# Rebalancing engine work in the fused cross-attention and MoE kernel: splits of later K/Q projections, evacuation and normalisation of the last head groups, order of an early weight split, and Tensor-engine start-up waits

A Trainium2 kernel in raw Bass, reviewed for correctness before it was run.

## The reference

~~~python
import numpy as np
import jax
import jax.numpy as jnp
def _softmax(x, axis=-1):
    return jax.nn.softmax(x, axis=axis)
def _gelu(x):
    return jax.nn.gelu(x, approximate=True)
def _silu(x):
    return jax.nn.silu(x)
def _sigmoid(x):
    return jax.nn.sigmoid(x)
def _layernorm(x, axis=-1, eps=1e-05):
    m = jnp.mean(x, axis=axis, keepdims=True)
    v = jnp.var(x, axis=axis, keepdims=True)
    return (x - m) / jnp.sqrt(v + eps)
def _scatter_add(tgt, idx, src, axis=0):
    return tgt.at[idx].add(src)
def _segment_sum(src, seg, n):
    return jax.ops.segment_sum(src, seg, n)
kernel_name = 'mk_xattn_ffn_d1_seqx_r4_ca4cc9'
def setup_inputs(seed: int=0):
    np.random.seed(seed)
    _w = jnp.asarray
    def _rec_inputs():
        import jax
        import jax.numpy as jnp
        _rk = jax.random.key(seed)
        x = -0.0002928 + 1 * jax.random.normal(jax.random.fold_in(_rk, 1), (2, 512, 256), jnp.float32)
        _lenS = 512 - jax.random.randint(jax.random.fold_in(_rk, 7), (2,), 0, max(1, 512 // 4) + 1, jnp.int32)
        _lenS2 = 1024 - jax.random.randint(jax.random.fold_in(_rk, 8), (2,), 0, max(1, 1024 // 4) + 1, jnp.int32)
        _ctx_1024P = jax.random.normal(jax.random.fold_in(_rk, 11), (2, 16, 256), jnp.float32)
        _ctx_1024c = jax.random.dirichlet(jax.random.fold_in(_rk, 511), 0.3 * jnp.ones((16,), jnp.float32), (2, 1024))
        _ctx_1024t = jnp.einsum('bsk,bkd->bsd', _ctx_1024c, _ctx_1024P)
        _ctx_1024t = _ctx_1024t * jax.lax.rsqrt(jnp.mean(jnp.square(_ctx_1024t)) + 1e-12) * 0.953939
        ctx_1024 = -1.39393e-06 + 0.999914 * (_ctx_1024t + 0.3 * jax.random.normal(jax.random.fold_in(_rk, 611), (2, 1024, 256), jnp.float32))
        return (x, ctx_1024)
    x, ctx_1024 = _rec_inputs()
    def _L0_xattn_setup():
        import jax, jax.numpy as jnp
        import numpy as np
        D_EMB = 256
        N_HEAD = 16
        D_K = D_EMB // N_HEAD
        def _heads(x):
            B, S, _ = x.shape
            return x.reshape(B, S, N_HEAD, D_K).transpose(0, 2, 1, 3)
        key = jax.random.key(seed)
        ks = jax.random.split(key, 11)
        B, S = (2, 512)
        s = 1.0 / np.sqrt(D_EMB)
        inp = {'Q': jax.random.normal(ks[0], (B, S, D_EMB), jnp.float32), 'K': jax.random.normal(ks[1], (B, S, D_EMB), jnp.float32), 'V': jax.random.normal(ks[2], (B, S, D_EMB), jnp.float32), 'W_Q': jax.random.normal(ks[3], (D_EMB, D_EMB), jnp.float32) * s, 'b_Q': jax.random.normal(ks[4], (D_EMB,), jnp.float32) * s, 'W_K': jax.random.normal(ks[5], (D_EMB, D_EMB), jnp.float32) * s, 'b_K': jax.random.normal(ks[6], (D_EMB,), jnp.float32) * s, 'W_V': jax.random.normal(ks[7], (D_EMB, D_EMB), jnp.float32) * s, 'b_V': jax.random.normal(ks[8], (D_EMB,), jnp.float32) * s, 'W_O': jax.random.normal(ks[9], (D_EMB, D_EMB), jnp.float32) * s, 'b_O': jax.random.normal(ks[10], (D_EMB,), jnp.float32) * s}
        return inp
    _L0_xattn_all = _L0_xattn_setup()
    _L0_xattn_in = {k: v for k, v in _L0_xattn_all.items() if k in ('W_Q', 'b_Q', 'W_K', 'b_K', 'W_V', 'b_V', 'W_O', 'b_O')}
    del _L0_xattn_all
    def _L0_ffn_setup():
        import jax, jax.numpy as jnp
        import numpy as np
        D_MODEL = 256
        H_SHARED = 512
        H_ROUTED = 256
        N_EXPERTS = 8
        TOP_K = 2
        key = jax.random.key(seed)
        ks = jax.random.split(key, 8)
        B, T = (2, 512)
        sc_d = 1.0 / np.sqrt(D_MODEL)
        sc_hs = 1.0 / np.sqrt(H_SHARED)
        sc_hr = 1.0 / np.sqrt(H_ROUTED)
        return {'x': jax.random.normal(ks[0], (B, T, D_MODEL), dtype=jnp.float32), 'router_w': jax.random.normal(ks[1], (N_EXPERTS, D_MODEL), dtype=jnp.float32) * sc_d, 'router_bias': jnp.zeros((N_EXPERTS,), dtype=jnp.float32), 'sw1': jax.random.normal(ks[2], (D_MODEL, H_SHARED), dtype=jnp.float32) * sc_d, 'sw3': jax.random.normal(ks[3], (D_MODEL, H_SHARED), dtype=jnp.float32) * sc_d, 'sw2': jax.random.normal(ks[4], (H_SHARED, D_MODEL), dtype=jnp.float32) * sc_hs, 'ew1': jax.random.normal(ks[5], (N_EXPERTS, D_MODEL, H_ROUTED), dtype=jnp.float32) * sc_d, 'ew2': jax.random.normal(ks[6], (N_EXPERTS, H_ROUTED, D_MODEL), dtype=jnp.float32) * sc_hr}
    _L0_ffn_all = _L0_ffn_setup()
    _L0_ffn_in = {k: v for k, v in _L0_ffn_all.items() if k in ('router_w', 'router_bias', 'sw1', 'sw3', 'sw2', 'ew1', 'ew2')}
    del _L0_ffn_all
    return {'x': x, 'ctx_1024': ctx_1024, 'L0_xattn_W_Q': _L0_xattn_in['W_Q'], 'L0_xattn_b_Q': _L0_xattn_in['b_Q'], 'L0_xattn_W_K': _L0_xattn_in['W_K'], 'L0_xattn_b_K': _L0_xattn_in['b_K'], 'L0_xattn_W_V': _L0_xattn_in['W_V'], 'L0_xattn_b_V': _L0_xattn_in['b_V'], 'L0_xattn_W_O': _L0_xattn_in['W_O'], 'L0_xattn_b_O': _L0_xattn_in['b_O'], 'L0_ffn_router_w': _L0_ffn_in['router_w'], 'L0_ffn_router_bias': _L0_ffn_in['router_bias'], 'L0_ffn_sw1': _L0_ffn_in['sw1'], 'L0_ffn_sw3': _L0_ffn_in['sw3'], 'L0_ffn_sw2': _L0_ffn_in['sw2'], 'L0_ffn_ew1': _L0_ffn_in['ew1'], 'L0_ffn_ew2': _L0_ffn_in['ew2']}
def reference(x, ctx_1024, L0_xattn_W_Q, L0_xattn_b_Q, L0_xattn_W_K, L0_xattn_b_K, L0_xattn_W_V, L0_xattn_b_V, L0_xattn_W_O, L0_xattn_b_O, L0_ffn_router_w, L0_ffn_router_bias, L0_ffn_sw1, L0_ffn_sw3, L0_ffn_sw2, L0_ffn_ew1, L0_ffn_ew2):
    import jax
    import jax.numpy as jnp
    def _L0_xattn_ref(Q, K, V, W_Q, b_Q, W_K, b_K, W_V, b_V, W_O, b_O):
        import jax, jax.numpy as jnp
        import numpy as np
        D_EMB = 256
        N_HEAD = 16
        D_K = D_EMB // N_HEAD
        def _heads(x):
            B, S, _ = x.shape
            return x.reshape(B, S, N_HEAD, D_K).transpose(0, 2, 1, 3)
        q = _heads(Q @ W_Q.T + b_Q)
        k = _heads(K @ W_K.T + b_K)
        v = _heads(V @ W_V.T + b_V)
        scale = 1.0 / jnp.sqrt(jnp.asarray(D_K, q.dtype))
        scores = jnp.einsum('bhqd,bhkd->bhqk', q, k) * scale
        probs = jax.nn.softmax(scores, axis=-1)
        attn = jnp.einsum('bhqk,bhkd->bhqd', probs, v)
        B, H, S, d = attn.shape
        attn = attn.transpose(0, 2, 1, 3).reshape(B, S, H * d)
        return attn @ W_O.T + b_O
    def _L0_ffn_ref(x, router_w, router_bias, sw1, sw3, sw2, ew1, ew2):
        import jax, jax.numpy as jnp
        import numpy as np
        D_MODEL = 256
        H_SHARED = 512
        H_ROUTED = 256
        N_EXPERTS = 8
        TOP_K = 2
        B, T, C = x.shape
        xf = x.reshape(-1, C)
        shared_out = jax.nn.silu(xf @ sw1) * (xf @ sw3) @ sw2
        s = jax.nn.sigmoid((xf @ router_w.T).astype(jnp.float32))
        sel_scores = s + router_bias.astype(jnp.float32)
        _, topk_idx = jax.lax.top_k(sel_scores, TOP_K)
        s_sel = jnp.take_along_axis(s, topk_idx, axis=1)
        denom = s_sel.sum(axis=1, keepdims=True)
        gates = jnp.where(denom > 1e-09, s_sel / (denom + 1e-09), 1.0 / TOP_K).astype(x.dtype)
        one_hot = jax.nn.one_hot(topk_idx, N_EXPERTS, dtype=x.dtype)
        comb = jnp.einsum('nke,nk->ne', one_hot, gates)
        h = jax.nn.gelu(jnp.einsum('nd,edh->neh', xf, ew1), approximate=False)
        y = jnp.einsum('neh,ehd->ned', h, ew2)
        routed_out = jnp.einsum('ned,ne->nd', y, comb)
        return (shared_out + routed_out).reshape(B, T, C)
    x = x + _L0_xattn_ref(_layernorm(x, axis=-1), ctx_1024, ctx_1024, L0_xattn_W_Q, L0_xattn_b_Q, L0_xattn_W_K, L0_xattn_b_K, L0_xattn_W_V, L0_xattn_b_V, L0_xattn_W_O, L0_xattn_b_O)
    x = x + _L0_ffn_ref(_layernorm(x, axis=-1), L0_ffn_router_w, L0_ffn_router_bias, L0_ffn_sw1, L0_ffn_sw3, L0_ffn_sw2, L0_ffn_ew1, L0_ffn_ew2)
    return x
_drawn_inputs = setup_inputs
def setup_inputs(seed=0):
    import zlib
    import numpy as np
    out = dict(_drawn_inputs(seed))
    spreads = {'L0_ffn_router_bias': (0.0, 0.1)}
    factors = {}
    for name, (base, spread) in spreads.items():
        noise = np.random.default_rng([zlib.crc32(name.encode()), seed]).standard_normal(out[name].shape)
        drawn = base * np.exp(spread * noise) if base else spread * noise
        out[name] = jnp.asarray(drawn.astype(out[name].dtype))
    for name, factor in factors.items():
        out[name] = (out[name] * factor).astype(out[name].dtype)
    return out
~~~

## The kernel before

This version passed the check below.

Parts that the change does not touch are left out, as marked.

~~~python
from contextlib import ExitStack
import concourse.bass as bass
from concourse import mybir
F32 = mybir.dt.float32
F32R = mybir.dt.float32r
BF16 = mybir.dt.bfloat16
ALU = mybir.AluOpType
ACT = mybir.ActivationFunctionType
AX = mybir.AxisListType
P = 128
B, S, T, D = 2, 512, 1024, 256
NH, DK = 16, 16
NE, HS = 8, 512
N = 512
KT = D // P
GH = 4
NG = B * NH // GH
HG = NH // GH
QT = S // P
KP = T // P // 2
UG = GH * KP
NU = NG * UG
H_LEAD = 6
LEAD = 22
TERMS = 6
KROWS = TERMS * DK
EPS = 1e-5
BF16_ONES = 1.0 + 2.0 ** -9 - 2.0 ** -16
SLOTS = 3
PR = 8
HR = 7
EW = 6
def xattn_ffn(nc, x, ctxT, wqT, wkT, wvT, woP, smalls, bias_rows, sw1, sw3, sw2, ew1, ew2, out):
    splits = [("w", 0), ("c", 0, 0), ("c", 0, 1), ("w", 1), ("w", 2), ("c", 1, 0), ("c", 1, 1)]
    jobs = [("T", 0, 0, 0), ("T", 0, 1, 0), ("K", 0, 0, 0), ("K", 0, 0, 1), ("Q", 0, 0, 0),
            ("K", 0, 1, 0), ("K", 0, 1, 1), ("Q", 0, 1, 0)] + [("V", 0, i, 0) for i in range(4)]
    jobs += [("T", 1, 0, 0), ("T", 1, 1, 0)]
    for m in range(2):
        jobs += [("K", 1, m, 0), ("K", 1, m, 1), ("Q", 1, m, 0)]
    jobs += [("B", 0, 0, 0)] + [("V", 1, i, 0) for i in range(4)]
    NJ = len(jobs)
    LAST_KQ = jobs.index(("Q", 1, 1, 0))
    POOL_MID = 9
    kq_jobs = [j for j in jobs if j[0] in "KQ"]
    kq_of = {j: c for c, j in enumerate(kq_jobs)}
    def job_frees(i, upto):
        return sum(1 for n in range(upto) if n % 4 == i)
    def around_unit(n):
        todo = []
        m = n + LEAD
        if m < NU:
            todo += [("max", m)]
        if n % 2 == 1 and n >= 5:
            q = n // 4 - 1
            if q < NU // 4:
                todo += [("pv", q, (n % 4) // 2)]
        if n % UG == 11 and n // UG + 1 < NG:
            todo += [("negmax", n // UG + 1)]
        g, r = n // UG - 1, n % UG
        if 0 <= g < NG:
            if r == 3:
                todo += [("evac", g)]
            if r == 5:
                todo += [("recip", g)]
            if g < NG - 1:
                if r == 9:
                    todo += [("sums", g)]
                if r == 10:
                    todo += [("norm", g)]
                if r == 14 and g % HG == HG - 1:
                    todo += [("oproj_part", g // HG), ("oproj", g // HG)]
        i = n - NU + H_LEAD
        if 0 <= i < H_LEAD:
            todo += [("h_part", i // 4, i % 4 // KT, i % KT)]
        r = n - 6 * UG
        if 1 <= r <= 4:
            todo += [("stats2", 0, r - 1)]
        if r == 5:
            todo += [("var2", 0)]
        if r == 6:
            todo += [("rstd2", 0)]
        if r == 11:
            todo += [("norm2", 0)]
        if r == 14:
            todo += [("xpose2", 0)]
        if 16 <= r <= 19:
            todo += [("logits", 0, r - 16)]
        if r == 22:
            todo += [("router", 0)]
        return todo
    steps = [("stats", 0), ("split", 0), ("rstd", 0), ("split", 1), ("norm1", 0), ("split", 2), ("split", 3)]
    steps += [("job", 0), ("job", 1), ("job", 2), ("mid", 0), ("mid", 1), ("split", 4), ("job", 3), ("mid", 2), ("job", 4)]
    steps += [("mid", 3), ("mid", 4), ("stats", 1), ("job", 5), ("rstd", 1), ("job", 6), ("mid", 5)]
    steps += [("norm1", 1), ("ones", 0), ("job", 7), ("split", 5), ("mid", 6), ("split", 6), ("mid", 7), ("ones", 1)]
    m = 0
    for n in range(8, NJ):
        steps.append(("job", n))
        if n == 13:
            steps.append(("wo",))
        for _ in range(min(2 if n >= 10 else 0, UG - m)):
            steps.append(("max", m))
            m += 1
        if n > 8 and n != LAST_KQ + 1:
            steps.append(("mid", n - 1))
        if n == LAST_KQ:
            steps += [("mid", n)] + [("max", i) for i in range(m, UG)] + [("negmax", 0)]
            m = UG
        if n > LAST_KQ:
            steps.append(("max", m))
            m += 1
    steps += [("mid", NJ - 1), ("clear",), ("ones", 2)] + [("max", i) for i in range(m, LEAD)]
    for n in range(NU + 6):
        if n < NU:
            steps.append(("unit", n))
        steps += around_unit(n)
    pairs = [(tb, k) for tb in range(2) for k in range(4 + NE)]
    steps += [("h_part", i // 4, i % 4 // KT, i % KT) for i in range(H_LEAD, 14)]
    steps += [("h", 0), ("h", 1), ("sums", NG - 1), ("norm", NG - 1)]
    steps += [("oproj_part", 1)] + [("h_part", 3, 1, kt) for kt in range(KT)]
    steps += [("h", 2), ("h", 3), ("oproj", 1)]
    for p in range(4, len(pairs)):
        tb, k = pairs[p]
        if p == 6:
            steps += [("stats2", 1, t) for t in range(4)]
        if p == 7:
            steps += [("var2", 1), ("rstd2", 1)]
# ... lines 127 to 141 left out
    steps.append(("y", 2 * (NE + 1) - 1))
    ring_at = {}
    for st in steps:
        if st[0] in ("max", "negmax", "sums", "oproj_part", "xpose2", "y"):
            ring_at[st] = len(ring_at)
        if st[0] == "logits" and st[2] == 0:
            ring_at[("router", st[1])] = len(ring_at)
        if st[0] == "oproj_part":
            ring_at[("oproj", st[1])] = ring_at.pop(st)
        if st[0] == "h_part" and st[1] < 2 and st[2:] == (0, 0):
            ring_at[("h", st[1])] = len(ring_at)
    def y_of_entry(i):
        tb, k = i // (4 + 2 * NE), i % (4 + 2 * NE)
# ... lines 155 to 158 left out
    NSW = 6
    NCH = NSW + 2 * 2 * NE
    sw_src = [sw1[0:P, :], sw1[P:D, :], sw3[0:P, :], sw3[P:D, :],
              sw2[0:2 * P, :].rearrange("(k p) n -> p k n", p=P), sw2[2 * P:, :].rearrange("(k p) n -> p k n", p=P)]
    EARLY = NSW + EW
# ... lines 164 to 168 left out
    with ExitStack() as ctx:
        def sb(name, shape, dt):
            return ctx.enter_context(nc.sbuf_tensor(name, shape, dt))
        def sem(name):
            return ctx.enter_context(nc.semaphore(name))
        psum = ctx.enter_context(nc.psum_tensor("psum", [P, 8, N], F32))
# ... lines 175 to 178 left out
        SWH = sb("SWH", [P, NSW, 1024], F32R)
        WH = sb("WH", [P, 10, N], F32R)
        XT = sb("XT", [P, 8, N], F32R)
        PB = sb("PB", [P, PR, 2 * N], F32)
        VA = sb("VA", [P, B, 8, NH, DK + 1], F32)
        QS = [sb(f"QS{i}", [P, GH, S], BF16) for i in range(SLOTS)]
        KS = [sb(f"KS{i}", [P, GH, T], BF16) for i in range(SLOTS)]
        RAW = sb("RAW", [P, 2, N], F32)
        TMP = sb("TMP", [P, 4, N], F32)
        PARTS = sb("PARTS", [P, 2, 3, N], BF16)
# ... lines 189 to 221 left out
        WK, WQ, WV = 0, 1, 2
# ... lines 223 to 225 left out
        U, RC, RU = TMP[:, 0, :], TMP[:, 1, :], TMP[:, 3, :]
# ... lines 227 to 232 left out
        qs_d = nc.dram_tensor("qs_d", (B, 2, 3, 2, DK, GH, S), BF16, kind="Internal").ap()
        ks_d = nc.dram_tensor("ks_d", (B, 2, 3, 2, DK, GH, T), BF16, kind="Internal").ap()
# ... lines 235 to 295 left out
        def _(sp):
# ... lines 297 to 329 left out
            def load_bias(g):
                sp.wait_ge(ring_empty, ring_at[("negmax", g)] + 1)
                for c in range(2):
                    sp.dma_start(QS[g % SLOTS][KROWS + c:KROWS + c + 1, :, :],
# ... lines 334 to 355 left out
            for g in range(NG):
                if g + 1 < NG:
                    load_bias(g + 1)
                if g + SLOTS < NG:
                    load_stack(g + SLOTS)
                sp.wait_ge(u_ready, g + 1)
                sp.dma_start(sums16[:, :], U[DK::32, :]).then_inc(su_loaded, 16)
                sp.wait_ge(su_recip, g + 1)
                sp.dma_start(RU[DK::32, :], rsum16[:, :]).then_inc(ru_loaded, 16)
                for c in range(2 * g, min(2 * g + 2, EARLY)):
                    load_chunk(c)
            for c in range(EARLY, NCH):
                load_chunk(c)
            for tb in range(2):
                sp.wait_ge(ring_empty, ring_at[("y", (tb + 1) * (NE + 1) - 1)] + 1)
                sp.dma_start(out.rearrange("(t p) d -> p t d", p=P)[:, 4 * tb:4 * tb + 4, :],
                             x_sb[:, 4 * tb:4 * tb + 4, :]).then_inc(stored, 16)
            sp.wait_ge(stored, 32)
        @block.gpsimd
        def _(pool):
# ... lines 376 to 379 left out
            for t in (ident, identb):
                pool.affine_select(out=t[:, :], in_=t[:, :], compare_op=ALU.not_equal, fill=1.0, base=0,
                                   pattern=[[-1, P]], channel_multiplier=1).then_inc(consts, 1)
            sv = sel[:, :].rearrange("p (a i) -> p a i", a=4)
            pool.affine_select(out=sv, in_=sv, compare_op=ALU.not_equal, fill=1.0, base=-DK,
                               pattern=[[-32, 4], [0, 32]], channel_multiplier=1).then_inc(consts, 1)
            pool.memset(RU, 0.0).then_inc(ru_zero, 1)
            pool.memset(VA[:, :, :, :, DK:DK + 1], 1.0).then_inc(consts, 1)
            for e in range(NE):
                pool.memset(desc[:, e:e + 1], float(NE - e)).then_inc(consts, 1)
            thirds = 0
            for st in steps:
# ... lines 392 to 398 left out
                elif st[0] == "mid" and jobs[st[1]][0] in "KQ":
                    n = st[1]
                    c = kq_of[jobs[n]]
                    if c >= POOL_MID:
                        pool.wait_ge(kq_hi, c + 1)
                        pool.wait_ge(job_free[n % 4], n // 4 + 1)
                        pool.tensor_tensor(TMP[:, c % 3, :], TMP[:, c % 3, :], parts[c % 3][:, 0, :], ALU.subtract)\
                            .then_inc(kq_rest, 1)
                        pool.wait_ge(kq_rest, c - POOL_MID + 1)
                        pool.tensor_scalar(parts[c % 3][:, 1, :], TMP[:, c % 3, :], 1.0, 1.0, ALU.mult, ALU.mult)\
                            .then_inc(kq_mid, 1)
# ... lines 410 to 413 left out
                elif st[0] == "ones":
                    pool.wait_ge(consts, 3 + 1 + NE)
                    pool.wait_ge(kq_split, thirds)
                    pool.wait_ge(ctx_lo, lows)
# ... lines 418 to 435 left out
            def split_chunk(c):
# ... lines 437 to 439 left out
                else:
# ... lines 441 to 444 left out
                    if c >= EARLY:
                        q = (c - EARLY) // 2
                        pool.wait_ge(ring_full, ring_at[("y", q // NE * (NE + 1) + 1 + q % NE)] + 1)
                pool.tensor_scalar(hi, RAW[:, c % 2, :], 1.0, 1.0, ALU.mult, ALU.mult).then_inc(pool_chain, 1)
                pool.wait_ge(pool_chain, 3 + c)
                pool.tensor_tensor(lo, RAW[:, c % 2, :], raw(hi), ALU.subtract).then_inc(w_split, 1)
            for g in range(NG):
                for c in range(2 * g, min(2 * g + 2, EARLY)):
                    split_chunk(c)
                pool.wait_ge(a_hi, g + 1)
                pool.tensor_tensor(ao[g % HG][1], RC, raw(ao[g % HG][0]), ALU.subtract).then_inc(a_lo, 1)
            for c in range(EARLY, NCH):
                split_chunk(c)
        @block.scalar
        def _(act):
# ... lines 460 to 462 left out
            def split_high(i):
# ... lines 464 to 467 left out
                else:
                    act.wait_ge(ld_ctx[it[2] if it[1] == 0 else 2], 16)
                    c0 = it[1] * T + it[2] * N
                    act.activation(ctx_hl[0][:, :, c0:c0 + N], craw[:, :, c0:c0 + N], ACT.Copy).then_inc(split_hi, 1)
            def job(n):
                kind, b, m, tb = jobs[n]
                if kind == "T":
                    act.wait_ge(jobs_done, n + 1)
                    act.activation(xt_hl[0][:, m, b, :], bank[n % 4][:, :], ACT.Copy).then_inc(xt_hi, 1)
                if kind == "V":
                    act.wait_ge(jobs_done, n + 1)
                    act.activation(VA[:, b, 2 * m:2 * m + 2, :, 0:DK],
                                   bank[n % 4].rearrange("p (t h d) -> p t h d", t=2, h=NH), ACT.Copy)\
                       .then_inc(job_free[n % 4], 1)
                if kind in "KQ":
# ... lines 483 to 489 left out
                    bias = bqk[:, m:m + 1] if kind == "Q" else bqk[:, 2 + m:3 + m]
                    act.activation(TMP[:, c % 3, :], bank[n % 4][:, :], ACT.Identity, bias=bias).then_inc(kq_hi, 1)
                    act.activation(parts[c % 3][:, 0, :], bank[n % 4][:, :], ACT.Identity, bias=bias)\
                        .then_inc(job_free[n % 4], 1)
            def unit(n):
                if n >= PR:
                    act.wait_ge(pv_done, 2 * (n // 4) - 2)
                elif n == 0:
                    act.wait_ge(pool_split, 2)
                    act.wait_ge(w_lo, 3)
                    act.wait_ge(ctx_lo, 4)
                for i in range(2):
                    act.wait_ge(scores_done, 2 * n + i + 1)
                    act.activation(PB[:, n % PR, i * N:(i + 1) * N], bank[(2 * n + i) % 3], ACT.Exp,
                                   scale=DK ** -0.5).then_inc(exp_done, 1)
            def hidden(p):
                tb, k = pairs[p]
                if p < 2:
                    act.wait_ge(ring_full, ring_at[("h", p)] + 1)
                else:
                    act.wait_ge(h_full, p - 1)
                if p == 0:
                    act.wait_ge(pv_done, 2 * (NU // 4 - 1))
                for i in range(1 if k < 4 else 2):
                    e = entry_of_pair(p) + i
                    if e >= 4:
                        act.wait_ge(ht_ready, e - 3)
                    act.activation(PB[:, e % 4, N:], h_bank(p, i), ACT.Silu if k < 4 else ACT.Gelu)\
                       .then_inc(g_ready, 1)
            for st in steps:
                if st[0] == "split":
                    split_high(st[1])
                elif st[0] == "job":
                    job(st[1])
                elif st[0] in ("rstd", "rstd2"):
                    deviation(st[1] + (1 if st[0] == "rstd" else 3), slice(4 * st[1], 4 * st[1] + 4))
                elif st[0] == "unit":
                    unit(st[1])
                elif st[0] == "evac":
                    g = st[1]
                    act.wait_ge(pv_done, 2 * (g + 1) * KP)
                    if g:
                        act.wait_ge(ring_empty, ring_at[("sums", g - 1)] + 1)
                    else:
                        act.wait_ge(kq_split, len(kq_jobs))
                        act.wait_ge(acc_zero, 1)
                    act.activation(U, acc, ACT.Copy).then_inc(u_ready, 1)
                elif st[0] == "norm":
                    g = st[1]
                    act.wait_ge(ring_empty, ring_at[("sums", g)] + 1)
                    if g == 0:
                        act.wait_ge(jobs_done, NJ)
                    if g == HG:
                        act.wait_ge(ring_full, ring_at[("oproj", 0)] + 1)
                    act.activation(ao[g % HG][0], RC, ACT.Copy).then_inc(a_hi, 1)
                elif st[0] == "xpose2":
                    b = st[1]
                    act.wait_ge(ring_full, ring_at[st] + 1)
                    for i in range(2):
                        act.activation(xt_hl[0][:, i, b, :], ring_bank(st, i), ACT.Copy).then_inc(t2_hi, 1)
                elif st[0] == "router":
                    b = st[1]
                    act.wait_ge(rt_logits, b + 1)
                    act.activation(rt[:, 1, 4 * b:4 * b + 4], rt[:, 0, 4 * b:4 * b + 4], ACT.Exp, scale=-1.0)\
                       .then_inc(rt_exp, 1)
                elif st[0] == "h":
                    hidden(st[1])
        @block.vector
        def _(dve):
            chain = [0]
            def link(ins):
                chain[0] += 1
                ins.then_inc(dve_chain, 1)
                dve.wait_ge(dve_chain, chain[0])
            def variances(b):
                ts = slice(4 * b, 4 * b + 4)
                for t in range(4 * b, 4 * b + 4):
                    last = dve.bn_aggr(mv[:, t, :], stats[:, t, :])
                link(last)
                dve.tensor_scalar(ve[:, ts], mv[:, ts, 1], EPS, None, ALU.add).then_inc(var_ready, 1)
            def refine_rstd(n, ts):
# ... lines 571 to 574 left out
                link(dve.tensor_scalar(nt1[:, ts], nt2[:, ts], -0.5, 1.5, ALU.mult, ALU.add))
                link(dve.tensor_tensor(rstd[:, ts], rstd0[:, ts], nt1[:, ts], ALU.mult))
            def normalise(t):
                dve.tensor_scalar(xn[:, t, :], x_sb[:, t, :], mv[:, t, 0:1], rstd[:, t:t + 1],
                                  ALU.subtract, ALU.mult).then_inc(xn_ready, 1)
            def split_low(i):
                it = splits[i]
                if it[0] == "w":
                    dve.wait_ge(split_hi, i + 1)
                    dve.tensor_tensor(w_hl[it[1]][1], wraw[:, it[1]], raw(w_hl[it[1]][0]), ALU.subtract)\
                        .then_inc(w_lo, 1)
            def job(n):
                kind, b, m, tb = jobs[n]
                if kind == "T":
                    i = 2 * b + m
                    dve.wait_ge(xt_hi, i + 1)
                    dve.tensor_tensor(xt_hl[1][:, m, b, :], bank[n % 4][:, :], raw(xt_hl[0][:, m, b, :]), ALU.subtract)\
                        .then_inc(job_free[n % 4], 1)
                if kind in "KQ" and kq_of[jobs[n]] < POOL_MID:
                    c = kq_of[jobs[n]]
                    dve.wait_ge(kq_hi, c + 1)
# ... lines 596 to 598 left out
                if kind == "B":
                    dve.wait_ge(jobs_done, n + 1)
                    dve.wait_ge(ld_rows, 16)
                    dve.tensor_tensor(bo_sb[:, :], bank[n % 4][:, 0:D], bo_sb[:, :], ALU.add)\
                       .then_inc(job_free[n % 4], 1)
            def route(st):
# ... lines 605 to 608 left out
                if b == 0:
                    dve.wait_ge(consts, 12)
                    dve.wait_ge(ld_rows, 16)
                ring_wait(st)
# ... lines 613 to 615 left out
                dve.wait_ge(rt_logits, b + 1)
                dve.tensor_copy(rs[:, 0, 0:1], lg[:, 0, 0:1]).then_inc(ring_empty, 1)
                dve.wait_ge(rt_exp, b + 1)
                bc = lambda v: v.broadcast_to([P, 4, NE])
# ... lines 620 to 645 left out
            def hidden(p):
                tb, k = pairs[p]
                for i in range(1 if k < 4 else 2):
# ... lines 649 to 652 left out
                    if k < 4:
                        freed = ring_empty if p < 2 else h_free[p % 2]
                        dve.tensor_tensor(gt, gt, h_bank(p, 1), ALU.mult).then_inc(freed, 1)
                        dve.wait_ge(freed, ring_at[("h", p)] + 1 if p < 2 else shared_before(pairs, p))
                    if e >= HR:
                        dve.wait_ge(ring_full, ring_at[("y", y_of_entry(e - HR))] + 1)
                    elif e == 2:
                        dve.wait_ge(ring_full, ring_at[("oproj", 1)] + 1)
                    link(dve.tensor_copy(hi, gt))
                    dve.tensor_tensor(lo, gt, raw(hi), ALU.subtract).then_inc(ht_ready, 1)
            def add_y(y):
                tb, k = y // (NE + 1), y % (NE + 1)
                ring_wait(("y", y))
                for t in range(4):
# ... lines 667 to 670 left out
                    else:
                        last = dve.scalar_tensor_tensor(out=dst, in0=src, scalar=comb[:, 4 * tb + t, k - 1:k],
                                                        in1=dst, op0=ALU.mult, op1=ALU.add)
                last.then_inc(ring_empty, 1)
                dve.wait_ge(ring_empty, ring_at[("y", y)] + 1)
            def ring_wait(st):
                dve.wait_ge(ring_full, ring_at[st] + 1)
            def maxima(m):
                g, r = m // UG, m % UG
                ring_wait(("max", m))
                k0 = 4 + 2 * (ring_at[("max", m)] % 2)
                dve.tensor_reduce(negm[:, g % 2, r // QT, r % QT:r % QT + 1],
                                  psum[:, k0:k0 + 2, :].rearrange("p a n -> p (a n)"), AX.X, ALU.max, negate=True)\
                   .then_inc(ring_empty, 1)
                if r == UG - 1:
                    dve.wait_ge(ring_empty, ring_at[("max", m)] + 1)
                    nv = negm[:, g % 2].rearrange("p j q -> p q j")
                    link(dve.tensor_copy(nhl[:, g % 2, :, 0, :], nv))
# ... lines 689 to 691 left out
                dve.wait_ge(t2_hi, 2 * b + i + 1)
                return dve.tensor_tensor(xt_hl[1][:, i, b, :], src, raw(xt_hl[0][:, i, b, :]), ALU.subtract)
            for st in steps:
                if st[0] == "mid":
                    job(st[1])
                elif st[0] == "clear":
                    dve.wait_ge(job_free[3], job_frees(3, NJ))
                    dve.memset(acc, 0.0).then_inc(acc_zero, 1)
                elif st[0] == "split":
                    split_low(st[1])
                elif st[0] == "stats":
                    dve.wait_ge(ld_x[st[1]], 16)
                    for t in range(4 * st[1], 4 * st[1] + 4):
                        last = dve.bn_stats(stats[:, t, :], x_sb[:, t, :])
                    link(last)
                    variances(st[1])
                elif st[0] == "norm1":
                    refine_rstd(1 + st[1], slice(4 * st[1], 4 * st[1] + 4))
                    for t in range(4 * st[1], 4 * st[1] + 4):
                        normalise(t)
                elif st[0] == "stats2":
                    b, t = st[1:]
                    dve.wait_ge(ring_empty, ring_at[("oproj", b)] + 1)
                    link(dve.bn_stats(stats[:, 4 * b + t, :], x_sb[:, 4 * b + t, :]))
                elif st[0] == "var2":
                    variances(st[1])
                elif st[0] == "norm2":
                    b = st[1]
                    if b == 0:
                        dve.wait_ge(scores_done, 2 * 6 * UG)
                    refine_rstd(3 + b, slice(4 * b, 4 * b + 4))
                    for t in range(4 * b, 4 * b + 4):
                        normalise(t)
                elif st[0] == "xpose2":
                    b = st[1]
                    ring_wait(st)
                    xt_low(0, b, ring_bank(st, 0))
                    xt_low(1, b, ring_bank(st, 1)).then_inc(ring_empty, 1)
                elif st[0] == "router":
                    route(st)
                elif st[0] == "max":
                    maxima(st[1])
                elif st[0] == "negmax":
                    g = st[1]
                    ring_wait(st)
                    src = ring_bank(st)
                    if g == 0:
                        dve.wait_ge(ru_zero, 1)
                    if g >= 2:
                        dve.wait_ge(bias_loaded[g % 2], 32 * (g // 2))
                    dve.tensor_copy(nrow[:, g % 2, :], src[0:2 * GH, :]).then_inc(ring_empty, 1)
                elif st[0] == "sums":
                    g = st[1]
                    ring_wait(st)
                    src = ring_bank(st)
                    if g:
                        dve.wait_ge(a_lo, g)
                    dve.tensor_tensor(RC, src[:, :], U, ALU.mult).then_inc(ring_empty, 1)
                elif st[0] == "recip":
                    dve.wait_ge(su_loaded, 16 * (st[1] + 1))
                    if st[1]:
                        dve.wait_ge(ru_loaded, 16 * st[1])
                    dve.reciprocal(rsum16[:, :], sums16[:, :]).then_inc(su_recip, 1)
                elif st[0] == "oproj":
                    b = st[1]
                    dve.wait_ge(bo_added, 8)
                    ring_wait(st)
                    for i in range(2):
                        t = 4 * b + 2 * i
                        dst = x_sb[:, t:t + 2, :]
                        last = dve.tensor_tensor(dst, ring_bank(st, i).rearrange("p (t n) -> p t n", t=2), dst, ALU.add)
                    last.then_inc(ring_empty, 1)
                elif st[0] == "h":
                    hidden(st[1])
# ... lines 766 to 768 left out
        def _(pe):
            def product(dst, a_hl, b_hl, first=True, last=True):
                for i, (u, v) in enumerate(((0, 0), (0, 1), (1, 0))):
                    r = pe.matmul(dst, a_hl[u], b_hl[v], start=first and i == 0, stop=last and i == 2)
                return r
            def job(n):
                kind, b, m, tb = jobs[n]
                o = bank[n % 4]
                if n >= 4:
                    pe.wait_ge(job_free[n % 4], n // 4)
                if kind == "B":
                    pe.wait_ge(ld_small, 16)
                    pe.wait_ge(ld_wo, 16)
                    for hg in range(HG):
                        r = pe.matmul(o[:, 0:D], bv_sb[:, hg:hg + 1].broadcast_to([P, P]), woraw[:, hg, :],
                                      start=(hg == 0), stop=(hg == HG - 1))
                elif kind == "T":
                    pe.wait_ge(xn_ready, 4 * b + 4)
                    pe.wait_ge(consts, 2)
                    for t in range(4):
                        r = pe.transpose(o[:, t * P:(t + 1) * P], xn[:, 4 * b + t, m * P:(m + 1) * P], ident[:, :])
                elif kind == "K":
                    pe.wait_ge(w_lo, 1)
                    pe.wait_ge(ctx_lo, 2 * b + tb + 1)
                    c0 = b * T + tb * N
                    for kt in range(KT):
                        r = product(o[:, :], [w[:, kt, m * P:(m + 1) * P] for w in w_hl[WK]],
                                    [c[:, kt, c0:c0 + N] for c in ctx_hl], kt == 0, kt == KT - 1)
                elif kind == "Q":
                    pe.wait_ge(w_lo, 2)
                    for kt in range(KT):
                        t = jobs.index(("T", b, kt, 0))
                        pe.wait_ge(job_free[t % 4], t // 4 + 1)
                    for kt in range(KT):
                        r = product(o[:, :], [w[:, kt, m * P:(m + 1) * P] for w in w_hl[WQ]],
                                    [t[:, kt, b, :] for t in xt_hl], kt == 0, kt == KT - 1)
                else:
                    pe.wait_ge(w_lo, 3)
                    pe.wait_ge(ctx_lo, 2 * b + (1 if m < 2 else 2))
                    for t in range(2):
                        c0 = b * T + (2 * m + t) * P
                        for kt in range(KT):
                            r = product(o[:, t * D:(t + 1) * D], [c[:, kt, c0:c0 + P] for c in ctx_hl],
                                        [w[:, kt, :] for w in w_hl[WV]], kt == 0, kt == KT - 1)
                r.then_inc(jobs_done, 1)
            def hidden_part(p, i, kt):
                tb, k = pairs[p]
                if k < 4:
                    w, c0 = SWH[:, 2 * i + kt, :], k * P
                else:
                    w, c0 = R1[:, (2 * (tb * NE + k - 4)) % EW, :], kt * D + i * P
                return product(h_bank(p, i), [w[:, u * N + c0:u * N + c0 + P] for u in range(2)],
                               [v[:, kt, tb, :] for v in xt_hl], kt == 0, kt == KT - 1)
            def ring_wait(st):
                if ring_at[st] >= 2:
                    pe.wait_ge(ring_empty, ring_at[st] - 1)
            for st in steps:
                if st[0] == "job":
                    job(st[1])
                elif st[0] == "unit":
                    n = st[1]
                    g, r = n // UG, n % UG
                    kp, j = r // GH, r % GH
                    s = g % SLOTS
                    if r == 0:
                        pe.wait_ge(bias_loaded[g % 2], 32 * (g // 2 + 1))
                        if g < SLOTS:
                            pe.wait_ge(ones, g + 1)
                        pe.wait_ge(stk_loaded[s], 96 * (g // SLOTS + 1))
                    for i in range(2):
                        t = 2 * n + i
                        if t < 3:
                            pe.wait_ge(job_free[t], job_frees(t, NJ))
                        else:
                            pe.wait_ge(exp_done, t - 2)
                        k0 = (2 * kp + i) * P
                        pe.matmul(bank[t % 3], KS[s][0:KROWS + 2, j, k0:k0 + P], QS[s][0:KROWS + 2, j, :],
                                  start=True, stop=True).then_inc(scores_done, 1)
                elif st[0] == "max":
                    m = st[1]
                    g, r = m // UG, m % UG
                    s, j, qt = g % SLOTS, r // QT, r % QT
                    if r == 0:
                        pe.wait_ge(stk_loaded[s], 96 * (g // SLOTS + 1))
                    ring_wait(st)
                    for half in range(2):
                        last = pe.matmul(ring_bank(st, half), QS[s][0:KROWS, j, qt * P:(qt + 1) * P],
                                         KS[s][0:KROWS, j, half * N:(half + 1) * N], start=True, stop=True)
                    last.then_inc(ring_full, 1)
                elif st[0] == "negmax":
# ... lines 859 to 862 left out
                    for qt in range(QT):
                        last = pe.matmul(o[0:2 * GH, qt * P:(qt + 1) * P],
                                         nhl[:, g % 2, qt].rearrange("p c j -> p (c j)"), identb[:, :],
                                         start=True, stop=True)
                    last.then_inc(ring_full, 1)
                elif st[0] == "pv":
                    q, kk = st[1:]
                    g, kp = q // KP, q % KP
                    if kk == 0:
                        pe.wait_ge(exp_done, 2 * (4 * q + 4))
                        if kp == 0:
                            if g:
                                pe.wait_ge(u_ready, g)
                            else:
                                pe.wait_ge(acc_zero, 1)
                    b, hg = g // HG, g % HG
                    for j in range(GH):
                        last = pe.matmul(acc[32 * j:32 * j + DK + 1, :], VA[:, b, 2 * kp + kk, GH * hg + j, :],
                                         PB[:, (4 * q + j) % PR, kk * N:(kk + 1) * N],
                                         start=(kp == 0 and kk == 0), stop=(kp == KP - 1 and kk == 1))
                    last.then_inc(pv_done, 1)
                elif st[0] == "sums":
                    g = st[1]
                    ring_wait(st)
                    o = ring_bank(st)
                    pe.wait_ge(ru_loaded, 16 * (g + 1))
                    pe.matmul(o[:, :], sel[:, :], RU, start=True, stop=True).then_inc(ring_full, 1)
                elif st[0] in ("oproj_part", "oproj"):
                    b = st[1]
                    if st[0] == "oproj_part":
                        groups = range(HG - 1)
                        pe.wait_ge(pool_split, 2)
                        ring_wait(("oproj", b))
                    else:
                        groups = range(HG - 1, HG)
                    pe.wait_ge(a_lo, HG * b + groups[-1] + 1)
                    for i in range(2):
                        o = ring_bank(("oproj", b), i)
                        for t in range(2):
                            t0 = (2 * i + t) * P
                            for hg in groups:
                                last = product(o[:, t * D:(t + 1) * D], [a[:, t0:t0 + P] for a in ao[hg]],
                                               [w[:, hg, :] for w in wo_hl],
                                               t == 0 and hg == 0, t == 1 and hg == HG - 1)
# ... lines 907 to 917 left out
                elif st[0] == "logits":
                    b, t = st[1:]
                    if t == 0:
                        pe.wait_ge(ring_empty, ring_at[("xpose2", b)] + 1)
                        ring_wait(("router", b))
                    o = ring_bank(("router", b))
# ... lines 924 to 928 left out
                elif st[0] == "h":
# ... lines 930 to 933 left out
                    if tb and k == 0:
                        pe.wait_ge(ring_empty, ring_at[("xpose2", 1)] + 1)
                    if pairs[p - 2][1] < 4:
                        pe.wait_ge(h_free[p % 2], shared_before(pairs, p - 2))
# ... lines 938 to 946 left out
                elif st[0] == "h_part":
                    p, i, kt = st[1:]
                    if (i, kt) == (0, 0):
# ... lines 950 to 954 left out
                        else:
                            pe.wait_ge(u_ready, NG)
                    last = hidden_part(p, i, kt)
                    if (i, kt) == (1, 1):
# ... lines 959 to 980 left out
_OUTS = [((1024, 256), 'float32')]
def kernel(**inputs):
# ... lines 983 to 1009 left out
    for name, v in data.items():
        v = _np.ascontiguousarray(v)
        arrays[f"in_{name}_dram"] = v
        args.append(nc.dram_tensor(f"in_{name}_dram", v.shape, _mybir.dt.from_np(v.dtype), kind="ExternalInput").ap())
    args.append(nc.dram_tensor("out_0_dram", (B * S, D), F32, kind="ExternalOutput").ap())
# ... lines 1015 to 1018 left out
~~~

## The change

The change evens out engine load. GpSimd takes the bf16 residual and middle-term work for all six K/Q projections of the second batch, where before it took only the last three. For head groups 6 and 7, VectorE takes over the copy of the attention accumulator out of PSUM and the high-part copy of the normalised output, so that ScalarE can spend the tail on exponentials and the first FFN activations. The W_V split moves two jobs later to shorten the path to the first projections, and a hook for warm-up matmuls is added with its count at zero.

~~~diff
--- before.py
+++ after.py
@@ -23,8 +23,10 @@
 H_LEAD = 6
 LEAD = 22
 TERMS = 6
 KROWS = TERMS * DK
+DVE_ENDS = 6
+WARM = 0
 EPS = 1e-5
 BF16_ONES = 1.0 + 2.0 ** -9 - 2.0 ** -16
 SLOTS = 3
 PR = 8
@@ -39,9 +41,9 @@
         jobs += [("K", 1, m, 0), ("K", 1, m, 1), ("Q", 1, m, 0)]
     jobs += [("B", 0, 0, 0)] + [("V", 1, i, 0) for i in range(4)]
     NJ = len(jobs)
     LAST_KQ = jobs.index(("Q", 1, 1, 0))
-    POOL_MID = 9
+    POOL_MID = 6
     kq_jobs = [j for j in jobs if j[0] in "KQ"]
     kq_of = {j: c for c, j in enumerate(kq_jobs)}
     def job_frees(i, upto):
         return sum(1 for n in range(upto) if n % 4 == i)
@@ -88,10 +90,10 @@
         if r == 22:
             todo += [("router", 0)]
         return todo
     steps = [("stats", 0), ("split", 0), ("rstd", 0), ("split", 1), ("norm1", 0), ("split", 2), ("split", 3)]
-    steps += [("job", 0), ("job", 1), ("job", 2), ("mid", 0), ("mid", 1), ("split", 4), ("job", 3), ("mid", 2), ("job", 4)]
-    steps += [("mid", 3), ("mid", 4), ("stats", 1), ("job", 5), ("rstd", 1), ("job", 6), ("mid", 5)]
+    steps += [("job", 0), ("job", 1), ("job", 2), ("mid", 0), ("mid", 1), ("job", 3), ("mid", 2), ("job", 4)]
+    steps += [("mid", 3), ("split", 4), ("mid", 4), ("stats", 1), ("job", 5), ("rstd", 1), ("job", 6), ("mid", 5)]
     steps += [("norm1", 1), ("ones", 0), ("job", 7), ("split", 5), ("mid", 6), ("split", 6), ("mid", 7), ("ones", 1)]
     m = 0
     for n in range(8, NJ):
         steps.append(("job", n))
@@ -524,18 +526,18 @@
                 elif st[0] in ("rstd", "rstd2"):
                     deviation(st[1] + (1 if st[0] == "rstd" else 3), slice(4 * st[1], 4 * st[1] + 4))
                 elif st[0] == "unit":
                     unit(st[1])
-                elif st[0] == "evac":
+                elif st[0] == "evac" and st[1] < DVE_ENDS:
                     g = st[1]
                     act.wait_ge(pv_done, 2 * (g + 1) * KP)
                     if g:
                         act.wait_ge(ring_empty, ring_at[("sums", g - 1)] + 1)
                     else:
                         act.wait_ge(kq_split, len(kq_jobs))
                         act.wait_ge(acc_zero, 1)
                     act.activation(U, acc, ACT.Copy).then_inc(u_ready, 1)
-                elif st[0] == "norm":
+                elif st[0] == "norm" and st[1] < DVE_ENDS:
                     g = st[1]
                     act.wait_ge(ring_empty, ring_at[("sums", g)] + 1)
                     if g == 0:
                         act.wait_ge(jobs_done, NJ)
@@ -721,8 +723,17 @@
                         dve.wait_ge(scores_done, 2 * 6 * UG)
                     refine_rstd(3 + b, slice(4 * b, 4 * b + 4))
                     for t in range(4 * b, 4 * b + 4):
                         normalise(t)
+                elif st[0] == "evac" and st[1] >= DVE_ENDS:
+                    g = st[1]
+                    dve.wait_ge(pv_done, 2 * (g + 1) * KP)
+                    dve.wait_ge(ring_empty, ring_at[("sums", g - 1)] + 1)
+                    dve.tensor_copy(U, acc).then_inc(u_ready, 1)
+                elif st[0] == "norm" and st[1] >= DVE_ENDS:
+                    g = st[1]
+                    dve.wait_ge(ring_empty, ring_at[("sums", g)] + 1)
+                    dve.tensor_copy(ao[g % HG][0], RC).then_inc(a_hi, 1)
                 elif st[0] == "xpose2":
                     b = st[1]
                     ring_wait(st)
                     xt_low(0, b, ring_bank(st, 0))
@@ -821,8 +832,12 @@
                                [v[:, kt, tb, :] for v in xt_hl], kt == 0, kt == KT - 1)
             def ring_wait(st):
                 if ring_at[st] >= 2:
                     pe.wait_ge(ring_empty, ring_at[st] - 1)
+            pe.wait_ge(consts, 2)
+            pe.wait_ge(ru_zero, 1)
+            for _ in range(WARM):
+                pe.matmul(bank[3], identb[:, :], RU.bitcast(BF16)[:, 0:N], start=True, stop=True)
             for st in steps:
                 if st[0] == "job":
                     job(st[1])
                 elif st[0] == "unit":
~~~

## The check

The check is the build for the chip, then a run in the instruction-level simulator with its race detector on. The run must end, and the outputs must be finite and agree with the reference within bounds. The ways it can end:

A. it passes
B. a data race: two accesses to the same memory (SBUF, PSUM or DRAM) that nothing orders, a PSUM bank conflict among them
C. a semaphore race: a wait that different increments can meet, or an increment or clear that is not ordered with a wait and can change what the wait sees
D. deadlock or hang: instructions wait on each other for ever, whether the build finds the cycle, the simulator stops, or the run times out
E. NaN or inf turns up in an output or on the way
F. wrong values: finite, but they differ from the reference by more than the check allows
G. a read of memory that was never written or still holds another tile's data, or an access out of bounds
H. the build refuses the kernel: no space, an operand or instruction that the hardware rules do not allow, or a check of the builder such as low-precision accumulation
I. the chip stops the program with an error

## The review, before the run

**`u_ready` now has two incrementers (the place that deserves the least trust).** ScalarE makes increments 1 to 6 and VectorE makes 7 and 8.
- VectorE's evac 6 waits `pv_done` >= 56. PE reached that only after `pe.wait_ge(u_ready, g)` with g=6, so increment 7 cannot overtake increment 6.
- The waits on `sums` 5 and `sums` 6 give the same order through SP and `ru_loaded`.
- PE's first group-7 `pv` waits `u_ready` >= 7, so accumulator bank reads and writes do not overlap.

**`a_hi` changes hands in the same way.** Before norm 6, VectorE runs `sums` 6, which has `dve.wait_ge(a_lo, g)` with g=6. GpSimd raises `a_lo` to 6 only after `a_hi` >= 6, so ScalarE's last increment comes first.

**U.**
- Evac 6 overwrites U after `ring_empty` passes `sums` 5. SP's read of U for the row sums lies upstream of that through `su_loaded`, `su_recip` and `ru_loaded`.
- VectorE now both writes U and later reads it in `sums`, with no direct link. The path is `u_ready`, SP DMA, reciprocal, `ru_loaded`, PE `sums`, `ring_full`, VectorE. Every hop is a semaphore.

**RC and `ao`.**
- Norm waits for VectorE's own `sums` completion through `ring_empty`. The next write of RC waits `a_lo`.
- `ao[2]` and `ao[3]` were last read by PE in `oproj` 0. ScalarE had an explicit wait at g == HG. VectorE is covered because its own `oproj` 0 step at n=78 did `ring_wait`, well before norm 6 at n=122.

**Self-waits on `ring_empty`.** VectorE is the only incrementer, so a wait above its own program position would hang.
- `sums` 5 is at n=105 and evac 6 at n=115. `sums` 6 is at n=121 and evac 7 at n=131.
- For norm 7, ring entries h0 and h1 precede `sums` 7, and VectorE runs `h` 0 and `h` 1 first. The count is reached.

**Deadlock in the tail.**
- PE reaches `pv(27,1)` at n=115 using only earlier VectorE steps.
- `route` at n=118 needs ScalarE past unit 118. That needs PE past `pv(28,0)`, which needs evac 6, already issued.
- `h` 2 waits `oproj` 1, which needs `a_lo` 8 and so norm 7. Norm 7 stands before `h` 2 in `steps`.

**Waits ScalarE no longer performs.** Its `hidden(0)` now needs only `pv_done` 62. Group q=30 used PB slots 0 to 3 and q=31 uses 4 to 7, and the hidden entries use `e % 4`. That is enough. VectorE still waits for 64 in evac 7 before `h` 0.

**POOL_MID = 6.**
- Jobs c=6..11 are n=14..19. The `kq_rest` wait is `c - POOL_MID + 1`, which starts at 1 and rescales.
- The `job_free` waits for n=14, 15 and 16 are 4, 4 and 5, which match the users of banks 2, 3 and 0.
- `kq_mid` passes from VectorE (6 increments) to GpSimd. The third-part code is not shown, but it must consume c=5's middle term before GpSimd goes on, as it did at the old 8/9 boundary.
- GpSimd touches only SBUF here (`TMP`, `parts`).

**Moved split 4.** ScalarE still performs splits in index order, so `split_hi` >= 5 means W_V. Jobs 3 and 4 need `w_lo` 1 and 2 only. The first user of `w_lo` 3 is V at job 8.

**PE start.** `consts` >= 2 and `ru_zero` >= 1 come from unconditional GpSimd set-up. `range(WARM)` is empty.

**Numerics and dtypes.** VectorE already writes rounded high parts with `dve.tensor_copy(hi, gt)`, and the low part is formed by subtracting the actual high part. The accumulator copy is fp32. GpSimd's bf16 rounding was already in use for c=9..11. The accumulator's unused rows are still the zeroes from `clear`.

The remaining doubt is aliasing in the lines not shown.

A 0.90, B 0.03, C 0.02, D 0.02, E 0.005, F 0.01, G 0.005, H 0.01, I 0.00

Forecast: A

## The result

The version passed the check.

## An earlier try

An earlier version of this change deadlocked:

~~~text
DeadlockException: Deadlock detected!
simulate(): machine quiescent with 10 timeline(s) still parked — deadlock:
  core 0 I-1355: parked on SemWait { wait: SyncWait { sync_type: semaphore, id: 152, ant_name: Some("ring_empty"), wait_mode: sem_ge_imm, wait_value: Some(147), wait_reg: None }, receive_overhead_ns: 8 }
  core 0 I-1357: parked on DeviceAcquire { device: Engine { engine: Activation, component: WAIT_STAGE }, role: OTHER, parts: DeviceParts { mask: 65535, mode: 0 } }
  core 0 I-2066: parked on SemWait { wait: SyncWait { sync_type: semaphore, id: 166, ant_name: Some("su_loaded"), wait_mode: sem_ge_imm, wait_value: Some(128), wait_reg: None }, receive_overhead_ns: 11 }
  core 0 I-241: parked on SemWait { wait: SyncWait { sync_type: semaphore, id: 157, ant_name: Some("u_ready"), wait_mode: sem_ge_imm, wait_value: Some(8), wait_reg: None }, receive_overhead_ns: 0 }
  core 0 I-4108: parked on DeviceAcquire { device: Engine { engine: PE, component: WAIT_STAGE }, role: OTHER, parts: DeviceParts { mask: 65535, mode: 0 } }
[cut]
~~~

From that version to this one:

~~~diff
--- before.py
+++ after.py
@@ -14,39 +14,41 @@
 N = 512
 KT = D // P
 GH = 4
 NG = B * NH // GH
 HG = NH // GH
 QT = S // P
 KP = T // P // 2
 UG = GH * KP
 NU = NG * UG
-H_LEAD = 8
+H_LEAD = 6
 LEAD = 22
 TERMS = 6
 KROWS = TERMS * DK
+DVE_ENDS = 6
+WARM = 0
 EPS = 1e-5
 BF16_ONES = 1.0 + 2.0 ** -9 - 2.0 ** -16
 SLOTS = 3
 PR = 8
 HR = 7
 EW = 6
 def xattn_ffn(nc, x, ctxT, wqT, wkT, wvT, woP, smalls, bias_rows, sw1, sw3, sw2, ew1, ew2, out):
     splits = [("w", 0), ("c", 0, 0), ("c", 0, 1), ("w", 1), ("w", 2), ("c", 1, 0), ("c", 1, 1)]
     jobs = [("T", 0, 0, 0), ("T", 0, 1, 0), ("K", 0, 0, 0), ("K", 0, 0, 1), ("Q", 0, 0, 0),
             ("K", 0, 1, 0), ("K", 0, 1, 1), ("Q", 0, 1, 0)] + [("V", 0, i, 0) for i in range(4)]
     jobs += [("T", 1, 0, 0), ("T", 1, 1, 0)]
     for m in range(2):
         jobs += [("K", 1, m, 0), ("K", 1, m, 1), ("Q", 1, m, 0)]
     jobs += [("B", 0, 0, 0)] + [("V", 1, i, 0) for i in range(4)]
     NJ = len(jobs)
     LAST_KQ = jobs.index(("Q", 1, 1, 0))
-    POOL_MID = 9
+    POOL_MID = 6
     kq_jobs = [j for j in jobs if j[0] in "KQ"]
     kq_of = {j: c for c, j in enumerate(kq_jobs)}
     def job_frees(i, upto):
         return sum(1 for n in range(upto) if n % 4 == i)
     def around_unit(n):
         todo = []
         m = n + LEAD
         if m < NU:
             todo += [("max", m)]
@@ -83,20 +85,20 @@
             todo += [("norm2", 0)]
         if r == 14:
             todo += [("xpose2", 0)]
         if 16 <= r <= 19:
             todo += [("logits", 0, r - 16)]
         if r == 22:
             todo += [("router", 0)]
         return todo
     steps = [("stats", 0), ("split", 0), ("rstd", 0), ("split", 1), ("norm1", 0), ("split", 2), ("split", 3)]
-    steps += [("job", 0), ("job", 1), ("job", 2), ("mid", 0), ("mid", 1), ("split", 4), ("job", 3), ("mid", 2), ("job", 4)]
-    steps += [("mid", 3), ("mid", 4), ("stats", 1), ("job", 5), ("rstd", 1), ("job", 6), ("mid", 5)]
+    steps += [("job", 0), ("job", 1), ("job", 2), ("mid", 0), ("mid", 1), ("job", 3), ("mid", 2), ("job", 4)]
+    steps += [("mid", 3), ("split", 4), ("mid", 4), ("stats", 1), ("job", 5), ("rstd", 1), ("job", 6), ("mid", 5)]
     steps += [("norm1", 1), ("ones", 0), ("job", 7), ("split", 5), ("mid", 6), ("split", 6), ("mid", 7), ("ones", 1)]
     m = 0
     for n in range(8, NJ):
         steps.append(("job", n))
         if n == 13:
             steps.append(("wo",))
         for _ in range(min(2 if n >= 10 else 0, UG - m)):
             steps.append(("max", m))
             m += 1
@@ -519,28 +521,28 @@
             for st in steps:
                 if st[0] == "split":
                     split_high(st[1])
                 elif st[0] == "job":
                     job(st[1])
                 elif st[0] in ("rstd", "rstd2"):
                     deviation(st[1] + (1 if st[0] == "rstd" else 3), slice(4 * st[1], 4 * st[1] + 4))
                 elif st[0] == "unit":
                     unit(st[1])
-                elif st[0] == "evac":
+                elif st[0] == "evac" and st[1] < DVE_ENDS:
                     g = st[1]
                     act.wait_ge(pv_done, 2 * (g + 1) * KP)
                     if g:
                         act.wait_ge(ring_empty, ring_at[("sums", g - 1)] + 1)
                     else:
                         act.wait_ge(kq_split, len(kq_jobs))
                         act.wait_ge(acc_zero, 1)
                     act.activation(U, acc, ACT.Copy).then_inc(u_ready, 1)
-                elif st[0] == "norm":
+                elif st[0] == "norm" and st[1] < DVE_ENDS:
                     g = st[1]
                     act.wait_ge(ring_empty, ring_at[("sums", g)] + 1)
                     if g == 0:
                         act.wait_ge(jobs_done, NJ)
                     if g == HG:
                         act.wait_ge(ring_full, ring_at[("oproj", 0)] + 1)
                     act.activation(ao[g % HG][0], RC, ACT.Copy).then_inc(a_hi, 1)
                 elif st[0] == "xpose2":
                     b = st[1]
@@ -716,18 +718,27 @@
                 elif st[0] == "var2":
                     variances(st[1])
                 elif st[0] == "norm2":
                     b = st[1]
                     if b == 0:
                         dve.wait_ge(scores_done, 2 * 6 * UG)
                     refine_rstd(3 + b, slice(4 * b, 4 * b + 4))
                     for t in range(4 * b, 4 * b + 4):
                         normalise(t)
+                elif st[0] == "evac" and st[1] >= DVE_ENDS:
+                    g = st[1]
+                    dve.wait_ge(pv_done, 2 * (g + 1) * KP)
+                    dve.wait_ge(ring_empty, ring_at[("sums", g - 1)] + 1)
+                    dve.tensor_copy(U, acc).then_inc(u_ready, 1)
+                elif st[0] == "norm" and st[1] >= DVE_ENDS:
+                    g = st[1]
+                    dve.wait_ge(ring_empty, ring_at[("sums", g)] + 1)
+                    dve.tensor_copy(ao[g % HG][0], RC).then_inc(a_hi, 1)
                 elif st[0] == "xpose2":
                     b = st[1]
                     ring_wait(st)
                     xt_low(0, b, ring_bank(st, 0))
                     xt_low(1, b, ring_bank(st, 1)).then_inc(ring_empty, 1)
                 elif st[0] == "router":
                     route(st)
                 elif st[0] == "max":
                     maxima(st[1])
@@ -816,18 +827,22 @@
                 if k < 4:
                     w, c0 = SWH[:, 2 * i + kt, :], k * P
                 else:
                     w, c0 = R1[:, (2 * (tb * NE + k - 4)) % EW, :], kt * D + i * P
                 return product(h_bank(p, i), [w[:, u * N + c0:u * N + c0 + P] for u in range(2)],
                                [v[:, kt, tb, :] for v in xt_hl], kt == 0, kt == KT - 1)
             def ring_wait(st):
                 if ring_at[st] >= 2:
                     pe.wait_ge(ring_empty, ring_at[st] - 1)
+            pe.wait_ge(consts, 2)
+            pe.wait_ge(ru_zero, 1)
+            for _ in range(WARM):
+                pe.matmul(bank[3], identb[:, :], RU.bitcast(BF16)[:, 0:N], start=True, stop=True)
             for st in steps:
                 if st[0] == "job":
                     job(st[1])
                 elif st[0] == "unit":
                     n = st[1]
                     g, r = n // UG, n % UG
                     kp, j = r // GH, r % GH
                     s = g % SLOTS
                     if r == 0:
~~~

## Which parts matter

Each of these was run through the same check:

- the change without its part at lines 43 to 43 (from `POOL_MID = 9`) of the kernel before: passed the check
- the change without its part at lines 725 to 825 (from `elif st[0] == "xpose2":`) of the kernel before: deadlocked ("DeadlockException: Deadlock detected! / simulate(): machine quiescent with 45 timeline(s) still parked — deadlock: /   core 0 I-1341: parked on SemWait { wait: SyncWait { sync_type: semaphore, id: 154, ant_name: Some("scores_done"), wait_mode: sem_ge_imm, wait_value: Some(237), wait_reg: None }, receive_overhead_ns: 8 }")

## Why

The earlier try decides which place is fragile: the numbering of ring entries against VectorE's order of increments.

**Self-waits on `ring_empty`.** The waits are absolute counts. The entries numbered before `sums` 6 (n=121) are:
- 128 `max` and 8 `negmax`
- 6 `sums`
- one each of `oproj`, `xpose2` and `router`

That makes 145, so norm 6 (n=122) and evac 7 (n=131) wait for 146. VectorE's own `sums` 6 is increment 146. With `H_LEAD = 6` the first `h_part`, which numbers `("h", 0)`, falls at n=122, after `sums` 6.

With `H_LEAD = 8` it fell at n=120, so `sums` 6 became entry 146 and its wait became 147. The log shows `wait_value: Some(147)` on `ring_empty`. There, on ScalarE, norm 6 stood before evac 7. On VectorE, `sums` 6 made increment 146, `recip` 7 (n=133) came next, and `("h", 0)`, which makes increment 147, came after the unit loop.

So ScalarE waited at norm 6 for an increment behind `recip` 7. `recip` 7 waited for `su_loaded` 128, SP for `u_ready` 8, and `u_ready` 8 was ScalarE's evac 7. The log shows both of those waits too. In this version the same slip would make VectorE wait for its own later increment (not run).

**Evac 6 on VectorE.** It stands at n=115 and waits `pv_done` 56, which PE completes with `pv(27,1)` at n=115. PE's `pv(28,0)` at n=117 waits `u_ready` 7. VectorE's `route` comes later, at n=118, so no cycle forms.

The run without the part at lines 725 to 825 shows the chain. ScalarE skips evac 6 and nobody replaces it. PE stops at `pv(28,0)` before unit 118, and ScalarE parks on `scores_done` 237 = 2·118 + 0 + 1. VectorE's `evac` branch is therefore required. That run also drops the PE start-up waits and does not isolate them.

**Hand-over of `u_ready` and `a_hi`.** `pv_done` 56 lies behind PE's `pe.wait_ge(u_ready, g)` with g=6, so ScalarE's sixth increment precedes VectorE's seventh. `a_hi` follows suit: `dve.wait_ge(a_lo, g)` in `sums` 6 requires `a_hi` 6. If the two were unordered, a wait could be met by either increment.

**`RC` and `ao`.** Norm reads `RC` after a completion wait on VectorE's own `sums`. ScalarE guarded the reuse of `ao` with `ring_full` of `oproj` 0. VectorE has already done that `ring_wait` at n=78.

**Norm 7.** `h0` is entry 146, `h1` is 147 and `sums` 7 is 148. VectorE runs both `h` steps before `sums` 7, so its count reaches 149.

**`PB`.** ScalarE no longer waits for `pv_done` 64 before `hidden(0)`, only for 62. The last group's units 124 to 127 use slots 4 to 7, and `hidden` writes `e % 4`, slots 0 to 3.

**POOL_MID.** With 9 the change also passes, so the value 6 is neither needed for correctness nor harmful. GpSimd's `kq_rest` wait, `c - POOL_MID + 1`, rescales with it.

**Not settled.** The moved `("split", 4)` and the PE start-up waits were not run alone. `WARM = 0` means the warm-up matmul was never issued.

## On a chip

The simulator pass does not settle a chip run, but the code keeps one known hazard covered: norm reads `RC` only after a `ring_empty` wait on `sums`, and the Trainium skill's Vector engine page says the drain between two consecutive Vector instructions does not make a read-after-write safe, and lists a semaphore as one remedy. Whether moving the copies shortens the tail on hardware rests on nothing shown.

## The review in hindsight

The forecast was right. The deciding step was the tail trace: "`route` at n=118 needs ScalarE past unit 118. That needs PE past `pv(28,0)`, which needs evac 6, already issued." The run without VectorE's branches stops on exactly that chain.

One real gap remains. Under self-waits the review lists step positions for `sums` 6 and evac 7 and works out entries only for norm 7. It never checks that `("h", 0)`, numbered at its first `h_part` but incremented only after the unit loop, falls behind `sums` 6. That holds by one step (n=122 against n=121) and depends on `H_LEAD`. The earlier try broke there, so this numbering deserved "least trust" more than the two incrementers of `u_ready`.

## What to carry to other kernels

Where a wait uses an absolute count derived from the order in which entries are numbered, check that every lower-numbered entry is also incremented earlier in the consumer's program. An entry numbered early by a prefetch but released late raises the threshold of every entry that is numbered after it but incremented before it. When work moves between engines, write down the old engine's waits and find each one, or a chain that implies it, in the moved step or in the new engine's earlier steps, and confirm that exactly one engine performs each trip. A trip that nobody performs can show up as a hang in another engine, as it did here.
